# A change to a kernel

A Trainium2 kernel in raw Bass. Each change is traced through the code before it is run; then its result is given, and at the end why.

## The inputs

The reference program's inputs, by name, type and shape:

~~~text
x: float32 [32, 256, 256]
ctx_768: float32 [32, 77, 192]
g_xattn: float32 [1]
g_ffn: float32 [1]
L0_xattn_Wq: float32 [256, 256]
L0_xattn_bq: float32 [256]
L0_xattn_Wk: float32 [192, 256]
L0_xattn_bk: float32 [256]
L0_xattn_Wv: float32 [192, 256]
L0_xattn_bv: float32 [256]
L0_xattn_W1: float32 [256, 512]
L0_xattn_b1: float32 [512]
L0_xattn_W2: float32 [512, 256]
L0_xattn_b2: float32 [256]
L0_ffn_gate_W: float32 [256, 8]
L0_ffn_gate_b: float32 [8]
L0_ffn_expert_W: float32 [8, 256, 256]
L0_ffn_expert_b: float32 [8, 256]
~~~

## The kernel

This version passes the check below. Parts that the changes do not touch are left out, as marked.

~~~python
from contextlib import ExitStack
import concourse.bass as bass
from concourse import mybir
F32 = mybir.dt.float32
F32R = mybir.dt.float32r
F16 = mybir.dt.float16
ALU = mybir.AluOpType
ACT = mybir.ActivationFunctionType
AX = mybir.AxisListType
P = 128
B, N, D = 32, 256, 256
M, DT = 77, 192
MP = M + M % 2
H = 16
DH = D // H
HID = 2 * D
E = 8
T = N // P
KC = D // P
HC = HID // P
YC = 96
YK = DT // YC
SLOT = 64
SHIFT = 3 * DH
PAIRS = H // 2
DV = DH + 1
LN_EPS = 1e-5
EPS, W_THRES, TOP_K = 1e-4, 0.1, 2
SCALE = float(DH) ** -0.5
MAX_CHUNKS = [[(0, 6)], [(6, 2), (8, 4)], [(12, 4)]]
CONSTS = 7 + E + 12
POOL_LOW = (1, 3, 5)
VECTOR_LOW = (0, 2, 4, 6, 7)
QUAD = 32
GATE_OPS = 21
STEADY = 4
LAST = B - 2
def gated_block(nc, x, y, g_xattn, g_ffn, Wq, bq, Wk, bk, Wv, bv, W1, b1, W2, b2,
# ... lines 39 to 42 left out
    with ExitStack() as ctx:
        def sb(name, shape, dt=F32):
            return ctx.enter_context(nc.sbuf_tensor(name, shape, dt))
        def bank(name):
            return ctx.enter_context(nc.psum_tensor(name, [P, 512], F32))
        def sem(name):
            return ctx.enter_context(nc.semaphore(name))
# ... lines 50 to 70 left out
        tanh_g = sb("tanh_g", [P, 2])
# ... lines 72 to 80 left out
        xb = sb("xb", [P, 2, T, D])
# ... lines 82 to 98 left out
        RING = 4
# ... lines 100 to 106 left out
        h_hi, h_lo = sb("h_hi", [P, HC, N], F32R), sb("h_lo", [P, HC, N], F32R)
        x1 = sb("x1", [P, 2, T, D])
        stats2, mv2 = sb("stats2", [P, T, 6]), sb("mv2", [P, T, 2])
        ve2, rstd2 = sb("ve2", [P, T]), sb("rstd2", [P, T])
        xn2 = sb("xn2", [P, T, D])
        x2T_hi, x2T_lo = sb("x2T_hi", [P, 2, KC, N], F32R), sb("x2T_lo", [P, 2, KC, N], F32R)
        gs, gshift, gexp, geq, gnot, gs2, gsel2, gmask, gp, gw = (
            sb(n, [P, T, E]) for n in ("gs", "gshift", "gexp", "geq", "gnot", "gs2", "gsel2", "gmask", "gp", "gw"))
        gm1, gf1, gm2, gf2, gsum, grs, gtot, grt = (
            sb(n, [P, T]) for n in ("gm1", "gf1", "gm2", "gf2", "gsum", "grs", "gtot", "grt"))
        comb = sb("comb", [P, 2, T, E])
        comb_stack = sb("comb_stack", [P, T, 3, QUAD])
        comb_hi = sb("comb_hi", [P, T, E], F32R)
        combT = sb("combT", [3 * QUAD, N], F32R)
        gateT = sb("gateT", [E, N])
        acc = sb("acc", [P, 2, T, D])
        G = [bank("g0"), bank("g1")]
        (G_X, G_Y, G_GATE, G_KV, G_Q, G_HIGH, G_COMB, G_BIAS, G_O, G_UP_A, G_UP_B, G_KEYS, G_DOWN,
         G_QS_A, G_QS_B, G_X2) = G * 8
        S = [bank("s0"), bank("s1")]
        TT = [bank("t0"), bank("t1")]
        X = [bank("e0"), bank("e1")]
        first_loaded = sem("first_loaded")
        w_loaded = sem("w_loaded")
        consts_ready, waits_met = sem("consts_ready"), sem("waits_met")
        w_hi_ready, w_lo_ready = sem("w_hi_ready"), sem("w_lo_ready")
        eb_hi_ready, eb_ready = sem("eb_hi_ready"), sem("eb_ready")
        tanh_ready, b2g_ready = sem("tanh_ready"), sem("b2g_ready")
        x_loaded = [sem("x_loaded0"), sem("x_loaded1")]
        y_loaded = [sem("y_loaded0"), sem("y_loaded1")]
        stats1_done, mv1_done = sem("stats1_done"), sem("mv1_done")
        ve1_done, rstd1_done, xn_done = sem("ve1_done"), sem("rstd1_done"), sem("xn_done")
        xb_done = sem("xb_done")
        xT_in_psum, yT_in_psum = sem("xT_in_psum"), sem("yT_in_psum")
        xnT_hi_done, xnT_lo_done = sem("xnT_hi_done"), sem("xnT_lo_done")
        yT_hi_done, yT_lo_done = sem("yT_hi_done"), sem("yT_lo_done")
        kv_in_psum, q_in_psum = sem("kv_in_psum"), sem("q_in_psum")
# ... lines 144 to 146 left out
        q_hi_done, q_lo_done, q_stacked = sem("q_hi_done"), sem("q_lo_done"), sem("q_stacked")
        hiT_in_psum, qhT_done, khT_done = sem("hiT_in_psum"), sem("qhT_done"), sem("khT_done")
        k_block_done = sem("k_block_done")
        max_scores, max_taken = sem("max_scores"), sem("max_taken")
        max_hi_done, max_lo_done = sem("max_hi_done"), sem("max_lo_done")
        kz_in_psum, kz_done = sem("kz_in_psum"), sem("kz_done")
        qs_in_psum = sem("qs_in_psum")
        qsa_done, qsb_done = sem("qsa_done"), sem("qsb_done")
        scores_ready, exps_done = sem("scores_ready"), sem("exps_done")
# ... lines 156 to 159 left out
        h_in_psum, relu_done = sem("h_in_psum"), sem("relu_done")
        h_lo_done = sem("h_lo_done")
        mlp_in_psum, x1_done = sem("mlp_in_psum"), sem("x1_done")
        stats2_done, mv2_done = sem("stats2_done"), sem("mv2_done")
# ... lines 164 to 173 left out
        FIRST, WEIGHTS = 9, 10
        def at_least(eng, semaphore, value):
            if not isinstance(value, int) or value > 0:
                eng.wait_ge(semaphore, value)
        def apart(eng):
            eng.sem_inc(waits_met, 1)
        def row(pair, u, d):
            return pair + (u + d) // 2, (u + d) % 2, 2 * pair + u + d
        def run(eng, step):
            for s in range(STEADY):
                step(s // 2, s % 2, s)
            with eng.Fori(STEADY // 2, LAST // 2) as pair:
                for u in range(2):
                    step(pair, u, STEADY + u)
            for s in range(LAST, B + 3):
                step(s // 2, s % 2, s)
        def rows_to(count):
            return min(count, B) if isinstance(count, int) else count
        def has(s, d):
            return 0 <= s + d < B
        @block.sync
        def _(sp):
            for dst, src in [(wq_f[:], Wq.rearrange("(k p) n -> p k n", p=P)),
# ... lines 197 to 203 left out
                             (b2_rows[:], b2.partition_broadcast(P))]:
                sp.dma_start(dst, src).then_inc(first_loaded, 16)
            sp.wait_ge(consts_ready, CONSTS)
            for dst, src in [(w1_f[:], W1.rearrange("(k p) n -> p k n", p=P)),
# ... lines 208 to 212 left out
                             (eb_f[2 * QUAD:2 * QUAD + E, :], expert_b[:])]:
                sp.dma_start(dst, src).then_inc(w_loaded, 16)
            sp.dma_start(b1_cols[:], b1.rearrange("(c p) -> p c", p=P), allow_slow_non_contiguous=True).then_inc(w_loaded, 16)
            for k in range(KC):
# ... lines 217 to 221 left out
        def _(pool):
# ... lines 223 to 229 left out
            pool.affine_select(out=own_head[:], in_=own_head[:], compare_op=ALU.is_ge, fill=0.0, base=0,
                               pattern=[[-DH, PAIRS], [0, M]], channel_multiplier=1).then_inc(consts_ready, 1)
            pool.wait_ge(consts_ready, 6)
            pool.affine_select(out=own_head[:], in_=own_head[:], compare_op=ALU.is_ge, fill=0.0, base=DH - 1,
                               pattern=[[DH, PAIRS], [0, M]], channel_multiplier=-1).then_inc(consts_ready, 1)
            for e in range(E):
                pool.memset(rank[:, :, e:e + 1], float(E - e)).then_inc(consts_ready, 1)
# ... lines 237 to 246 left out
            pool.memset(v_hi[:, :, :, DH:DV], 1.0).then_inc(consts_ready, 1)
            pool.memset(v_lo[:, :, :, DH:DV], 0.0).then_inc(consts_ready, 1)
            pool.wait_ge(consts_ready, CONSTS)
            def first_norm_scale(b):
                pool.wait_ge(mv1_done, 2 * b + 2)
                pool.tensor_tensor(ve1[:], mv1[:, :, 1], ln_eps[:], ALU.add).then_inc(ve1_done, 1)
                pool.wait_ge(ve1_done, b + 1)
                at_least(pool, xn_done, 2 * b)
                pool.tensor_tensor(rstd1[:], ve1[:], minus_half[:], ALU.pow).then_inc(rstd1_done, 1)
            def second_norm_scale(b):
                pool.wait_ge(mv2_done, 2 * b + 2)
                pool.tensor_tensor(ve2[:], mv2[:, :, 1], ln_eps[:], ALU.add).then_inc(ve2_done, 1)
                pool.wait_ge(ve2_done, b + 1)
                pool.tensor_tensor(rstd2[:], ve2[:], minus_half[:], ALU.pow).then_inc(rstd2_done, 1)
            def x_with_bias(b, u):
                at_least(pool, x1_done, b - 1)
                pool.tensor_tensor(xb[:, u], x_sb[:, u], b2g_rows[:].unsqueeze(1).to_broadcast([P, T, D]),
                                   ALU.add).then_inc(xb_done, 1)
            def p_low(b, g):
                r = g % RING
                pool.wait_ge(exps_done, 16 * b + 2 * g + 2)
                pool.tensor_tensor(p_lo[:, r].rearrange("m h n -> m (h n)"), p_f[:, r, :],
                                   p_hi[:, r].rearrange("m h n -> m (h n)"), ALU.subtract).then_inc(p_lo_pool, 1)
            def k_rest(b):
                pool.wait_ge(k_hi_done, b + 1)
                at_least(pool, kz_in_psum, b)
                high = k_hi[:].rearrange("m (h d) -> m h d", h=H)
                pool.tensor_tensor(k_stack[:, :, DH:2 * DH], kv[:, 0:D].rearrange("m (h d) -> m h d", h=H),
                                   high, ALU.subtract).then_inc(k_split, 1)
                pool.tensor_copy(k_stack[:, :, 0:DH], high).then_inc(k_split, 1)
                pool.tensor_copy(k_stack[:, :, 2 * DH:3 * DH], high).then_inc(k_split, 1)
            def q_low(b):
                pool.wait_ge(q_hi_done, b + 1)
                at_least(pool, qs_in_psum, 2 * b)
                pool.tensor_tensor(q_stack[:, :, :, 2 * DH:3 * DH].rearrange("p t h d -> p (t h) d"),
                                   q[:].rearrange("p t (h d) -> p (t h) d", h=H),
                                   q_hi[:].rearrange("p t (h d) -> p (t h) d", h=H),
                                   ALU.subtract).then_inc(q_lo_done, 1)
            def stack_comb(b, u):
                pool.wait_ge(gate_op, GATE_OPS * b + GATE_OPS)
                at_least(pool, combT_in_psum, b)
                pool.tensor_tensor(comb_hi[:], comb[:, u], zeros[:], ALU.add).then_inc(comb_rounded, 1)
                pool.wait_ge(comb_rounded, b + 1)
                high = comb_hi[:].bitcast(F32)
                for i in range(2):
                    pool.tensor_tensor(comb_stack[:, :, i, 0:E], high, zeros[:], ALU.add).then_inc(comb_stacked, 1)
                pool.tensor_tensor(comb_stack[:, :, 2, 0:E], comb[:, u], high, ALU.subtract).then_inc(comb_stacked, 1)
            def v_parts(b, u):
                at_least(pool, av_done, 8 * (b - 1))
                v = kv[:, D:2 * D].rearrange("m (h d) -> m h d", h=H)
                apart(pool)
                pool.tensor_copy(v_hi[:, u, :, 0:DH], v).then_inc(v_split, 1)
                pool.wait_ge(v_split, 2 * b + 1)
                pool.tensor_tensor(v_lo[:, u, :, 0:DH], v, v_hi[:, u, :, 0:DH], ALU.subtract).then_inc(v_split, 1)
            def key_blocks(b):
                pool.wait_ge(khT_done, b + 1)
                at_least(pool, max_scores, 6 * b)
                for c in range(KC):
                    pool.tensor_tensor(k_block[:, c * PAIRS:(c + 1) * PAIRS, :], own_head[:],
                                       khT[:, c, :].unsqueeze(1).to_broadcast([P, PAIRS, M]),
                                       ALU.mult).then_inc(k_block_done, 1)
            pool.wait_ge(b2g_ready, 1)
            pool.wait_ge(x_loaded[0], 16)
# ... lines 310 to 335 left out
        def _(act):
            def load(pair, u, b):
                at_least(act, xn_done, 2 * (b - 1))
                at_least(act, xb_done, b - 1)
                act.dma_start(x_sb[:, u], x_pairs[pair, u]).then_inc(x_loaded[u], 16)
                at_least(act, yT_in_psum, b - 1)
                act.dma_start(y_sb[:, u], y_pairs[pair, u]).then_inc(y_loaded[u], 16)
            load(0, 0, 0)
            load(0, 1, 1)
            act.wait_ge(first_loaded, 16 * FIRST)
            act.activation(tanh_g[:], gates[:], ACT.Tanh).then_inc(tanh_ready, 1)
            for hi, full in ((wkv_hi, wkv_f), (wq_hi, wq_f)):
                act.activation(hi[:], full[:], ACT.Copy).then_inc(w_hi_ready, 1)
            def weights_high():
                act.wait_ge(w_loaded, 16 * WEIGHTS)
                for i in (0, 2):
                    act.activation(eb_stack[i * QUAD:(i + 1) * QUAD], eb_f[i * QUAD:(i + 1) * QUAD], ACT.Copy)\
                       .then_inc(eb_hi_ready, 1)
                for hi, full in ((w1_hi, w1_f), (w2_hi, w2_f), (gw_hi, gw_f), (we_hi, we_f)):
                    act.activation(hi[:], full[:], ACT.Copy).then_inc(w_hi_ready, 1)
            def xnT_high(b):
                act.wait_ge(xT_in_psum, b + 1)
                at_least(act, q_in_psum, b)
                act.activation(xnT_hi[:].rearrange("p k n -> p (k n)"), G_X[:], ACT.Copy).then_inc(xnT_hi_done, 1)
            def yT_high(b):
                act.wait_ge(yT_in_psum, b + 1)
                at_least(act, kv_in_psum, b)
                act.activation(yT_hi[:].rearrange("p k m -> p (k m)"), G_Y[0:YC, 0:YK * M], ACT.Copy).then_inc(yT_hi_done, 1)
            def gateT_copy(b):
                act.wait_ge(gateT_in_psum, b + 1)
                at_least(act, gate_in_psum, b)
                act.activation(gateT[:], G_GATE[0:E, 0:N], ACT.Identity, bias=gb_cols[:]).then_inc(gateT_done, 1)
            def combT_copy(b):
                act.wait_ge(combT_in_psum, b + 1)
                at_least(act, bias_in_psum, b)
                act.activation(combT[:], G_COMB[0:3 * QUAD, 0:N], ACT.Copy).then_inc(combT_done, 1)
            def exps(b, g):
                r = g % RING
                act.wait_ge(scores_ready, 8 * b + g + 1)
                at_least(act, av_done, 8 * b + g - RING + 1)
                act.activation(p_f[:, r, :], TT[g % 2][0:M, :], ACT.Exp, scale=SCALE).then_inc(exps_done, 1)
                act.activation(p_hi[:, r].rearrange("m h n -> m (h n)"), TT[g % 2][0:M, :], ACT.Exp,
                               scale=SCALE).then_inc(exps_done, 1)
            def k_high(b):
                act.wait_ge(kv_done, b + 1)
                at_least(act, hiT_in_psum, b)
                at_least(act, k_split, 3 * b)
                act.activation(k_hi[:], kv[:, 0:D], ACT.Copy).then_inc(k_hi_done, 1)
            def q_stack_high(b):
                act.wait_ge(q_hi_done, b + 1)
                at_least(act, qs_in_psum, 2 * b)
                act.activation(q_stack[:, :, :, 0:2 * DH].rearrange("p t h (c d) -> p (t h) c d", c=2),
                               q_hi[:].rearrange("p t (h d) -> p (t h) d", h=H).unsqueeze(2).to_broadcast([P, T * H, 2, DH]),
                               ACT.Copy).then_inc(q_stacked, 1)
            def highT_copies(b):
                act.wait_ge(hiT_in_psum, b + 1)
                at_least(act, k_block_done, 2 * b)
                at_least(act, max_scores, 6 * b)
                src = G_HIGH[:].bitcast(F16)
                act.activation(khT[:], src[:, KC * N:KC * (N + MP)].rearrange("p (k m) -> p k m", k=KC)[:, :, 0:M],
                               ACT.Copy).then_inc(khT_done, 1)
                act.activation(qhT[:].rearrange("p k n -> p (k n)"), src[:, 0:KC * N], ACT.Copy).then_inc(qhT_done, 1)
            def oT_high(b):
                act.wait_ge(oT_in_psum, b + 1)
                at_least(act, h_in_psum, 2 * b)
                act.activation(oT_hi[:].rearrange("p k n -> p (k n)"), G_O[:], ACT.Copy).then_inc(oT_hi_done, 1)
            def relus(b, c):
                act.wait_ge(h_in_psum, 2 * b + c + 1)
                at_least(act, h_lo_done, 2 * b)
                at_least(act, mlp_in_psum, b)
                for j in range(2):
                    for to in (h_hi, h_f):
                        act.activation(to[:, 2 * c + j, :], (G_UP_A, G_UP_B)[c][:, j * N:(j + 1) * N], ACT.Relu,
                                       bias=b1_cols[:, 2 * c + j:2 * c + j + 1]).then_inc(relu_done, 1)
            def kz_copies(b):
                act.wait_ge(kz_in_psum, b + 1)
                at_least(act, scores_ready, 8 * b)
                src = G_KEYS[:].bitcast(F16)[:, 0:PAIRS * MP].rearrange("p (j m) -> p j m", j=PAIRS)[:, :, 0:M]
                for e in range(2):
                    act.activation(kz[e * SLOT:(e + 1) * SLOT, :, e, :], src[e * SLOT:(e + 1) * SLOT],
                                   ACT.Copy).then_inc(kz_done, 1)
            def qs_copy_a(b):
                act.wait_ge(qs_in_psum, 2 * b + 1)
                act.activation(qsT[:, 0:4, :].rearrange("p j n -> p (j n)"), G_QS_A[:].bitcast(F16), ACT.Copy).then_inc(qsa_done, 1)
            def qs_copy_b(b):
                act.wait_ge(qs_in_psum, 2 * b + 2)
                act.activation(qsT[:, 4:8, :].rearrange("p j n -> p (j n)"), G_QS_B[:].bitcast(F16), ACT.Copy).then_inc(qsb_done, 1)
            def x2T_high(b, u):
                act.wait_ge(x2T_in_psum, b + 1)
                at_least(act, expert_in_psum, 8 * (b - 1))
                at_least(act, gateT_in_psum, b - 1)
                act.activation(x2T_hi[:, u].rearrange("p k n -> p (k n)"), G_X2[:], ACT.Copy).then_inc(x2T_hi_done, 1)
            def gate_exps(b):
                act.wait_ge(gate_op, GATE_OPS * b + 3)
                act.activation(gexp[:], gshift[:], ACT.Exp).then_inc(gate_exp, 1)
            def store(pair, u, b):
                act.wait_ge(expert_added, 16 * b + 16)
                act.dma_start(out_pairs[pair, u], acc[:, u]).then_inc(stored[u], 16)
# ... lines 434 to 488 left out
        def _(pe):
            pe.wait_ge(consts_ready, CONSTS)
            pe.wait_ge(w_lo_ready, 2)
            def split_product(out_ap, pairs):
                n = 3 * len(pairs)
                i = 0
                for s_hi, s_lo, m_hi, m_lo in pairs:
                    for a, c in ((s_lo, m_hi), (s_hi, m_lo), (s_hi, m_hi)):
                        mm = pe.matmul(out_ap, a, c, start=(i == 0), stop=(i == n - 1))
                        i += 1
                return mm
            def transposes_x(b, u):
                pe.wait_ge(xn_done, 2 * b + 2)
                at_least(pe, qsb_done, b)
                for k in range(KC):
                    for t in range(T):
                        mm = pe.transpose(G_X[:, k * N + t * P:k * N + (t + 1) * P], xn[:, t, k * P:(k + 1) * P], ident32[:])
                mm.then_inc(xT_in_psum, 1)
            def gate_scores(b, u):
                pe.wait_ge(x2T_lo_done, b + 1)
                pe.wait_ge(xnT_lo_done, rows_to(b + 3))
                mm = split_product(G_GATE[:, 0:N],
                                   [(gw_hi[:, k, :], gw_lo[:, k, :], x2T_hi[:, u, k, :], x2T_lo[:, u, k, :])
                                    for k in range(KC)])
                mm.then_inc(gateT_in_psum, 1)
            def gate_transposes(b):
                pe.wait_ge(gateT_done, b + 1)
                apart(pe)
                for t in range(T):
                    mm = pe.transpose(G_GATE[:, N + t * E:N + (t + 1) * E], gateT[:, t * P:(t + 1) * P], ident32[0:E, 0:E])
                mm.then_inc(gate_in_psum, 1)
            def transposes_y(pair, b, u):
                pe.wait_ge(y_loaded[u], 16 * (pair + 1))
                at_least(pe, qsa_done, b)
                at_least(pe, x2T_lo_done, b - 1)
                for k in range(YK):
                    mm = pe.transpose(G_Y[0:YC, k * M:(k + 1) * M], y_sb[:, u, k * YC:(k + 1) * YC], ident32[0:M, 0:M])
                mm.then_inc(yT_in_psum, 1)
            def scores(b, g):
                if g == 0:
                    pe.wait_ge(kz_done, 2 * b + 2)
                    pe.wait_ge(qsa_done, b + 1)
                    pe.wait_ge(qsb_done, b + 1)
                at_least(pe, exps_done, 2 * (8 * b + g - 1))
                for e in range(2):
                    mm = pe.matmul(TT[g % 2][0:M, e * N:(e + 1) * N], kz[:, g, e, :], qsT[:, g, :],
                                   start=True, stop=True)
                mm.then_inc(scores_ready, 1)
            def attend(b, u, g):
                if g == 0:
                    pe.wait_ge(v_split, 2 * b + 2)
                    pe.wait_ge(max_taken, 6 * b + 6)
                if g in VECTOR_LOW:
                    pe.wait_ge(p_lo_vector, len(VECTOR_LOW) * b + VECTOR_LOW.index(g) + 1)
                else:
                    pe.wait_ge(p_lo_pool, len(POOL_LOW) * b + POOL_LOW.index(g) + 1)
                r, half = g % RING, g // 4
                for e in range(2):
                    h = 2 * g + e
                    for t in range(T):
                        at = (t * (H // 2) + h % (H // 2)) * DV
                        hi, lo = p_hi[:, r, e, t * P:(t + 1) * P], p_lo[:, r, e, t * P:(t + 1) * P]
                        dst = S[half][:, at:at + DV]
                        pe.matmul(dst, lo, v_hi[:, u, h, :], start=True, stop=False)
                        pe.matmul(dst, hi, v_lo[:, u, h, :], start=False, stop=False)
                        mm = pe.matmul(dst, hi, v_hi[:, u, h, :], start=False, stop=True)
                mm.then_inc(av_done, 1)
            def combT_transposes(b, u):
                pe.wait_ge(comb_stacked, 3 * b + 3)
                at_least(pe, qsb_done, rows_to(b + 2))
                at_least(pe, q_done, rows_to(b + 3))
                for t in range(T):
                    mm = pe.transpose(G_COMB[0:3 * QUAD, t * P:(t + 1) * P],
                                      comb_stack[:, t].rearrange("p c e -> p (c e)"), ident32[:])
                mm.then_inc(combT_in_psum, 1)
            def expert_biases(b):
                pe.wait_ge(combT_done, b + 1)
                at_least(pe, qhT_done, rows_to(b + 3))
                for t in range(T):
                    mm = pe.matmul(G_BIAS[:, t * D:(t + 1) * D], combT[:, t * P:(t + 1) * P], eb_stack[:],
                                   start=True, stop=True)
                mm.then_inc(bias_in_psum, 1)
            def keys_values(b):
                pe.wait_ge(yT_lo_done, b + 1)
                mm = split_product(G_KV[0:M, :], [(yT_hi[:, k, :], yT_lo[:, k, :], wkv_hi[:, k, :], wkv_lo[:, k, :])
                                                  for k in range(YK)])
                mm.then_inc(kv_in_psum, 1)
            def queries(b):
                pe.wait_ge(xnT_lo_done, b + 1)
                at_least(pe, gate_op, GATE_OPS * (b - 2) + 1)
                for t in range(T):
                    rows = slice(t * P, (t + 1) * P)
                    mm = split_product(G_Q[:, t * D:(t + 1) * D],
                                       [(xnT_hi[:, k, rows], xnT_lo[:, k, rows], wq_hi[:, k, :], wq_lo[:, k, :])
                                        for k in range(KC)])
                mm.then_inc(q_in_psum, 1)
# ... lines 585 to 595 left out
            def scores_for_max(b, i):
                t, c = divmod(i, len(MAX_CHUNKS))
                if i == 0:
                    pe.wait_ge(qhT_done, b + 1)
                    pe.wait_ge(k_block_done, 2 * b + 1)
                if i == 1:
# ... lines 602 to 612 left out
            def output_transposes(b):
                pe.wait_ge(o_done, 4 * b + 4)
                at_least(pe, q_done, rows_to(b + 2))
                at_least(pe, combT_done, b)
                for k in range(KC):
                    for t in range(T):
                        mm = pe.transpose(G_O[:, k * N + t * P:k * N + (t + 1) * P], o[:, t, k * P:(k + 1) * P], ident32[:])
                mm.then_inc(oT_in_psum, 1)
            def mlp_up(b, c):
                pe.wait_ge(oT_lo_done, b + 1)
                if c == 0:
                    at_least(pe, acc_started, b)
                    at_least(pe, qhT_done, rows_to(b + 2))
                for j in range(2):
                    cols = slice((2 * c + j) * P, (2 * c + j + 1) * P)
                    mm = split_product((G_UP_A, G_UP_B)[c][:, j * N:(j + 1) * N],
                                       [(w1_hi[:, k, cols], w1_lo[:, k, cols], oT_hi[:, k, :], oT_lo[:, k, :])
                                        for k in range(KC)])
                mm.then_inc(h_in_psum, 1)
            def key_stack_transposes(b):
                pe.wait_ge(k_split, 3 * b + 3)
                at_least(pe, relu_done, 8 * (b - 1) + 4)
                pe.wait_ge(qhT_done, b + 1)
                dst = G_KEYS[:].bitcast(F16)
                for j in range(PAIRS):
                    mm = pe.transpose(dst[:, j * MP:j * MP + M], k_stack[:, 2 * j:2 * j + 2, :].rearrange("m h r -> m (h r)"),
                                      ident16[0:M, 0:M])
                mm.then_inc(kz_in_psum, 1)
            def mlp_down(b):
                pe.wait_ge(h_lo_done, 2 * b + 1)
                pe.wait_ge(relu_done, 8 * b + 8)
                for t in range(T):
                    rows = slice(t * P, (t + 1) * P)
                    for c in range(HC):
                        if t == 0 and c == HC // 2:
                            pe.wait_ge(h_lo_done, 2 * b + 2)
                        for i, (a, w) in enumerate(((h_lo, w2_hi), (h_hi, w2_lo), (h_hi, w2_hi))):
                            mm = pe.matmul(G_DOWN[:, t * D:(t + 1) * D], a[:, c, rows], w[:, c, :],
                                           start=(c == 0 and i == 0), stop=(c == HC - 1 and i == 2))
                mm.then_inc(mlp_in_psum, 1)
            def query_stack_transposes(b, c):
                if c == 0:
                    pe.wait_ge(q_lo_done, b + 1)
                    pe.wait_ge(q_stacked, b + 1)
                    pe.wait_ge(max_lo_done, b + 1)
                    pe.wait_ge(kz_done, 2 * b + 2)
                else:
                    at_least(pe, x1_done, b)
                    pe.wait_ge(q_done, b + 1)
                dst = (G_QS_A, G_QS_B)[c][:].bitcast(F16)
                for j in range(4):
                    for t in range(T):
                        mm = pe.transpose(dst[:, j * N + t * P:j * N + (t + 1) * P],
                                          q_stack[:, t, 8 * c + 2 * j:8 * c + 2 * j + 2, :].rearrange("p h r -> p (h r)"),
                                          ident16[:])
                mm.then_inc(qs_in_psum, 1)
            def second_norm_transposes(b):
                pe.wait_ge(xn2_done, 2 * b + 2)
                at_least(pe, qsa_done, rows_to(b + 2))
                for k in range(KC):
                    for t in range(T):
                        mm = pe.transpose(G_X2[:, k * N + t * P:k * N + (t + 1) * P], xn2[:, t, k * P:(k + 1) * P], ident32[:])
                mm.then_inc(x2T_in_psum, 1)
            def experts(b, u, i):
                t, c = i % T, i // T
                at_least(pe, expert_added, 16 * b + 2 * (i - 1))
                rows, cols = slice(t * P, (t + 1) * P), slice(c * 2 * D, (c + 1) * 2 * D)
                mm = split_product(X[i % 2][:],
                                   [(x2T_hi[:, u, k, rows], x2T_lo[:, u, k, rows], we_hi[:, k, cols], we_lo[:, k, cols])
                                    for k in range(KC)])
                mm.then_inc(expert_in_psum, 1)
            def step(pair, u, s):
                _, _, b = row(pair, u, 0)
                _, mu, m = row(pair, u, -1)
                _, eu, e = row(pair, u, -2)
                _, fu, f = row(pair, u, -3)
                front, mid, first, last = has(s, 0), has(s, -1), has(s, -2), has(s, -3)
                if front:
                    transposes_x(b, u)
                if mid:
                    scores(m, 0)
                    scores(m, 1)
                if first:
                    gate_scores(e, eu)
                if front:
                    transposes_y(pair, b, u)
                if last:
                    experts(f, fu, 4)
                if mid:
                    scores(m, 2)
                if first:
                    gate_transposes(e)
                if last:
                    experts(f, fu, 5)
                if mid:
                    attend(m, mu, 0)
                    scores(m, 3)
                if front:
                    keys_values(b)
                if mid:
                    attend(m, mu, 1)
                    scores(m, 4)
                if front:
                    queries(b)
                if mid:
                    attend(m, mu, 2)
                    scores(m, 5)
                if last:
# ... lines 721 to 780 left out
        def _(dve):
            dve.wait_ge(first_loaded, 16 * FIRST)
            dve.wait_ge(tanh_ready, 1)
            dve.tensor_scalar(b2g_rows[:], b2_rows[:], tanh_g[:, 0:1], None, ALU.mult).then_inc(b2g_ready, 1)
            dve.tensor_scalar(ffn_scale[:], tanh_g[:, 1:2], 1.0 / TOP_K, None, ALU.mult).then_inc(b2g_ready, 1)
            for i, (lo, hi, full) in enumerate(((wkv_lo, wkv_hi, wkv_f), (wq_lo, wq_hi, wq_f))):
                dve.wait_ge(w_hi_ready, i + 1)
# ... lines 788 to 790 left out
            def weights_low():
                dve.wait_ge(w_loaded, 16 * WEIGHTS)
                rows = slice(QUAD, 2 * QUAD)
                dve.tensor_copy(eb_stack[rows], eb_f[rows]).then_inc(eb_ready, 1)
                dve.wait_ge(eb_ready, 1)
                dve.tensor_tensor(eb_stack[rows], eb_f[rows], eb_stack[rows].bitcast(F32), ALU.subtract).then_inc(eb_ready, 1)
                for i, (lo, hi, full) in enumerate(((w1_lo, w1_hi, w1_f), (w2_lo, w2_hi, w2_f), (gw_lo, gw_hi, gw_f),
                                                    (we_lo, we_hi, we_f))):
                    dve.wait_ge(w_hi_ready, i + 3)
                    dve.tensor_tensor(lo[:], full[:], hi[:].bitcast(F32), ALU.subtract).then_inc(w_lo_ready, 1)
            def first_norm_stats(pair, b, u):
                dve.wait_ge(x_loaded[u], 16 * (pair + 1))
                for t in range(T):
                    dve.bn_stats(stats1[:, t, :], x_sb[:, u, t, :]).then_inc(stats1_done, 1)
                for t in range(T):
                    dve.wait_ge(stats1_done, 2 * b + t + 1)
                    apart(dve)
                    dve.bn_aggr(mv1[:, t, :], stats1[:, t, :]).then_inc(mv1_done, 1)
            def first_norm(b, u):
                dve.wait_ge(rstd1_done, b + 1)
                dve.wait_ge(mv1_done, 2 * b + 2)
                at_least(dve, xT_in_psum, b)
                for t in range(T):
                    dve.tensor_scalar(xn[:, t, :], x_sb[:, u, t, :], mv1[:, t, 0:1], rstd1[:, t:t + 1],
                                      ALU.subtract, ALU.mult).then_inc(xn_done, 1)
            def xnT_low(b):
                dve.wait_ge(xnT_hi_done, b + 1)
                dve.tensor_tensor(xnT_lo[:].rearrange("p k n -> p (k n)"), G_X[:],
                                  xnT_hi[:].bitcast(F32).rearrange("p k n -> p (k n)"), ALU.subtract).then_inc(xnT_lo_done, 1)
            def yT_low(b):
                dve.wait_ge(yT_hi_done, b + 1)
                dve.tensor_tensor(yT_lo[:].rearrange("p k m -> p (k m)"), G_Y[0:YC, 0:YK * M],
                                  yT_hi[:].bitcast(F32).rearrange("p k m -> p (k m)"), ALU.subtract).then_inc(yT_lo_done, 1)
            def p_low(b, g):
                r = g % RING
                dve.wait_ge(exps_done, 16 * b + 2 * g + 2)
                dve.tensor_tensor(p_lo[:, r].rearrange("m h n -> m (h n)"), p_f[:, r, :],
                                  p_hi[:, r].rearrange("m h n -> m (h n)"), ALU.subtract).then_inc(p_lo_vector, 1)
            def start_acc(pair, b, u):
                dve.wait_ge(bias_in_psum, b + 1)
                at_least(dve, stored[u], 16 * pair)
                dve.tensor_tensor(acc[:, u].rearrange("p t d -> p (t d)"), G_BIAS[:],
                                  x1[:, u].rearrange("p t d -> p (t d)"), ALU.add).then_inc(acc_started, 1)
            def add_experts(b, u, i):
                t, c = i % T, i // T
                dve.wait_ge(expert_in_psum, 8 * b + i + 1)
                if i < 2:
                    dve.wait_ge(acc_started, b + 1)
                for j in range(2):
                    if j == 1:
                        dve.wait_ge(expert_added, 16 * b + 2 * i + 1)
                    elif i >= 2:
                        dve.wait_ge(expert_added, 16 * b + 2 * i - 2)
                    dve.scalar_tensor_tensor(out=acc[:, u, t, :], in0=X[i % 2][:, j * D:(j + 1) * D],
                                             scalar=comb[:, u, t, 2 * c + j:2 * c + j + 1], in1=acc[:, u, t, :],
                                             op0=ALU.mult, op1=ALU.add).then_inc(expert_added, 1)
            def kv_with_bias(b):
                dve.wait_ge(kv_in_psum, b + 1)
                at_least(dve, k_split, 3 * b)
                at_least(dve, v_split, 2 * b)
                dve.tensor_tensor(kv[:], G_KV[0:M, :], bkv_rows[:], ALU.add).then_inc(kv_done, 1)
            def q_with_bias(b):
                dve.wait_ge(q_in_psum, b + 1)
                at_least(dve, q_lo_done, b)
                dve.tensor_tensor(q[:], G_Q[:].rearrange("p (t d) -> p t d", t=T),
                                  bq_rows[:].unsqueeze(1).to_broadcast([P, T, D]), ALU.add).then_inc(q_done, 1)
                dve.wait_ge(q_done, b + 1)
                at_least(dve, hiT_in_psum, b)
                at_least(dve, q_stacked, b)
                dve.tensor_copy(q_hi[:], q[:]).then_inc(q_hi_done, 1)
            def normalise(b, half):
                dve.wait_ge(av_done, 8 * b + 4 * half + 4)
                src = S[half][:, 0:T * (H // 2) * DV].rearrange("p (t h d) -> p t h d", t=T, h=H // 2)
                dve.reciprocal(rden[:, half], src[:, :, :, DH]).then_inc(rden_done, 1)
                dve.wait_ge(rden_done, 2 * b + half + 1)
                if half == 0:
                    at_least(dve, oT_in_psum, b)
                for t in range(T):
                    dve.tensor_tensor(o[:, t, half * P:(half + 1) * P].rearrange("p (h d) -> p h d", h=H // 2),
                                      src[:, t, :, 0:DH],
                                      rden[:, half, t, :].unsqueeze(2).to_broadcast([P, H // 2, DH]),
                                      ALU.mult).then_inc(o_done, 1)
            def take_max(b, i):
                t, c = divmod(i, len(MAX_CHUNKS))
                h, n = MAX_CHUNKS[c][0][0], sum(k for _, k in MAX_CHUNKS[c])
                dve.wait_ge(max_scores, 6 * b + i + 1)
                if i == 0:
                    at_least(dve, max_lo_done, b)
                dve.tensor_reduce(row_max[:, t, h:h + n], S[i % 2][:, 0:n * M].rearrange("p (h m) -> p h m", h=n),
                                  AX.X, ALU.max).then_inc(max_taken, 1)
            def stack_max(b):
                dve.wait_ge(max_taken, 6 * b + 6)
                at_least(dve, qs_in_psum, 2 * b)
                flat = q_stack[:].rearrange("p t h r -> p (t h) r")
                mx = row_max[:].rearrange("p t h -> p (t h)")
                dve.tensor_copy(flat[:, :, SHIFT], mx).then_inc(max_hi_done, 1)
                dve.wait_ge(max_hi_done, b + 1)
                dve.tensor_tensor(flat[:, :, SHIFT + 1], mx, flat[:, :, SHIFT], ALU.subtract).then_inc(max_lo_done, 1)
            def oT_low(b):
                dve.wait_ge(oT_hi_done, b + 1)
                dve.tensor_tensor(oT_lo[:].rearrange("p k n -> p (k n)"), G_O[:],
                                  oT_hi[:].bitcast(F32).rearrange("p k n -> p (k n)"), ALU.subtract).then_inc(oT_lo_done, 1)
            def h_low(b, c):
                dve.wait_ge(relu_done, 8 * b + 4 * c + 4)
                part = slice(2 * c, 2 * c + 2)
                dve.tensor_tensor(h_lo[:, part, :], h_f[:, part, :], h_hi[:, part, :].bitcast(F32),
                                  ALU.subtract).then_inc(h_lo_done, 1)
            def add_mlp(b, u):
                dve.wait_ge(mlp_in_psum, b + 1)
                dve.wait_ge(xb_done, b + 1)
                dve.scalar_tensor_tensor(out=x1[:, u].rearrange("p t d -> p (t d)"), in0=G_DOWN[:], scalar=tanh_g[:, 0:1],
                                         in1=xb[:, u].rearrange("p t d -> p (t d)"), op0=ALU.mult, op1=ALU.add)\
                   .then_inc(x1_done, 1)
            def second_norm_stats(b, u):
                dve.wait_ge(x1_done, b + 1)
                for t in range(T):
                    dve.bn_stats(stats2[:, t, :], x1[:, u, t, :]).then_inc(stats2_done, 1)
                for t in range(T):
                    dve.wait_ge(stats2_done, 2 * b + t + 1)
                    apart(dve)
                    dve.bn_aggr(mv2[:, t, :], stats2[:, t, :]).then_inc(mv2_done, 1)
            def second_norm(b, u):
                dve.wait_ge(rstd2_done, b + 1)
                for t in range(T):
                    dve.tensor_scalar(xn2[:, t, :], x1[:, u, t, :], mv2[:, t, 0:1], rstd2[:, t:t + 1],
                                      ALU.subtract, ALU.mult).then_inc(xn2_done, 1)
            def x2T_low(b, u):
                dve.wait_ge(x2T_hi_done, b + 1)
                dve.tensor_tensor(x2T_lo[:, u].rearrange("p k n -> p (k n)"), G_X2[:],
                                  x2T_hi[:, u].bitcast(F32).rearrange("p k n -> p (k n)"), ALU.subtract).then_inc(x2T_lo_done, 1)
            def link(b, k, ins):
                ins.then_inc(gate_op, 1)
                dve.wait_ge(gate_op, GATE_OPS * b + k)
            def wide(a):
                return a[:].unsqueeze(2).to_broadcast([P, T, E])
            def gate_logits(b):
                dve.wait_ge(gate_in_psum, b + 1)
                link(b, 1, dve.tensor_scalar(gs[:], G_GATE[:, N:N + T * E].rearrange("p (t e) -> p t e", t=T), EPS, None,
                                             ALU.max))
                link(b, 2, dve.tensor_reduce(gm1[:], gs[:], AX.X, ALU.max))
                link(b, 3, dve.tensor_tensor(gshift[:], gs[:], wide(gm1), ALU.subtract))
            def gate_best(b):
                link(b, 4, dve.tensor_tensor(geq[:], gs[:], wide(gm1), ALU.is_equal))
                link(b, 5, dve.tensor_tensor(geq[:], geq[:], rank[:], ALU.mult))
                link(b, 6, dve.tensor_reduce(gf1[:], geq[:], AX.X, ALU.max))
                link(b, 7, dve.tensor_tensor(gnot[:], rank[:], wide(gf1), ALU.not_equal))
                link(b, 8, dve.tensor_tensor(gs2[:], gs[:], gnot[:], ALU.mult))
                link(b, 9, dve.tensor_reduce(gm2[:], gs2[:], AX.X, ALU.max))
            def gate_second(b):
                link(b, 10, dve.tensor_tensor(geq[:], gs2[:], wide(gm2), ALU.is_equal))
                link(b, 11, dve.tensor_tensor(geq[:], geq[:], rank[:], ALU.mult))
                link(b, 12, dve.tensor_reduce(gf2[:], geq[:], AX.X, ALU.max))
                link(b, 13, dve.tensor_tensor(gsel2[:], rank[:], wide(gf2), ALU.is_equal))
                link(b, 14, dve.scalar_tensor_tensor(out=gmask[:], in0=gsel2[:], scalar=1.0, in1=gnot[:],
                                                     op0=ALU.add, op1=ALU.subtract))
            def gate_weights(b, u):
                dve.wait_ge(gate_exp, b + 1)
                link(b, 15, dve.tensor_reduce(gsum[:], gexp[:], AX.X, ALU.add))
                link(b, 16, dve.reciprocal(grs[:], gsum[:]))
                link(b, 17, dve.tensor_tensor(gp[:], gexp[:], wide(grs), ALU.mult))
                link(b, 18, dve.scalar_tensor_tensor(out=gw[:], in0=gp[:], scalar=W_THRES, in1=gmask[:],
                                                     op0=ALU.max, op1=ALU.mult))
                link(b, 19, dve.tensor_reduce(gtot[:], gw[:], AX.X, ALU.add))
                link(b, 20, dve.reciprocal(grt[:], gtot[:]))
                link(b, 21, dve.scalar_tensor_tensor(out=comb[:, u], in0=gw[:], scalar=ffn_scale[:, 0:1], in1=wide(grt),
                                                     op0=ALU.mult, op1=ALU.mult))
            def step(pair, u, s):
                _, _, b = row(pair, u, 0)
                _, mu, m = row(pair, u, -1)
                e_pair, eu, e = row(pair, u, -2)
                _, fu, f = row(pair, u, -3)
                n_pair, nu, n = row(pair, u, 1)
                front, mid, first, last = has(s, 0), has(s, -1), has(s, -2), has(s, -3)
                if front:
                    xnT_low(b)
                if mid:
                    p_low(m, 0)
                if front:
                    yT_low(b)
                if first:
                    gate_logits(e)
                if last:
                    add_experts(f, fu, 4)
                if first:
                    gate_best(e)
                if mid:
                    p_low(m, 2)
                if last:
                    add_experts(f, fu, 5)
                if front:
                    kv_with_bias(b)
                if first:
                    gate_second(e)
                if front:
                    q_with_bias(b)
                if mid:
                    p_low(m, 4)
                if last:
                    add_experts(f, fu, 6)
                if mid:
                    p_low(m, 6)
                    p_low(m, 7)
                    normalise(m, 0)
                if first:
                    gate_weights(e, eu)
                if last:
                    add_experts(f, fu, 7)
                if mid:
                    normalise(m, 1)
                if front:
                    take_max(b, 0)
                if first:
                    start_acc(e_pair, e, eu)
                if front:
                    take_max(b, 1)
                if mid:
                    oT_low(m)
                if has(s, 1):
                    first_norm_stats(n_pair, n, nu)
                if front:
                    take_max(b, 2)
                if first:
                    add_experts(e, eu, 0)
                if front:
                    take_max(b, 3)
                if mid:
                    h_low(m, 0)
                if front:
                    take_max(b, 4)
                if mid:
                    h_low(m, 1)
                if first:
                    add_experts(e, eu, 1)
                if front:
                    take_max(b, 5)
                    stack_max(b)
                if has(s, 1):
                    first_norm(n, nu)
                if mid:
                    add_mlp(m, mu)
                    second_norm_stats(m, mu)
                if first:
                    add_experts(e, eu, 2)
                if mid:
                    second_norm(m, mu)
                if first:
                    add_experts(e, eu, 3)
                if mid:
                    x2T_low(m, mu)
                if s == 0:
                    weights_low()
            first_norm_stats(0, 0, 0)
            first_norm(0, 0)
            run(dve, step)
_INS = ['x', 'ctx_768', 'g_xattn', 'g_ffn', 'L0_xattn_Wq', 'L0_xattn_bq', 'L0_xattn_Wk', 'L0_xattn_bk',
        'L0_xattn_Wv', 'L0_xattn_bv', 'L0_xattn_W1', 'L0_xattn_b1', 'L0_xattn_W2', 'L0_xattn_b2',
        'L0_ffn_gate_W', 'L0_ffn_gate_b', 'L0_ffn_expert_W', 'L0_ffn_expert_b']
def kernel(**inputs):
# ... lines 1049 to 1053 left out
    for name in _INS:
        a = np.ascontiguousarray(inputs[name])
        arrays[f"in_{name}"] = a
        args.append(nc.dram_tensor(f"in_{name}", a.shape, mybir.dt.from_np(a.dtype), kind="ExternalInput").ap())
    args.append(nc.dram_tensor("out", (B, N, D), F32, kind="ExternalOutput").ap())
# ... lines 1059 to 1061 left out
~~~

## The check

Each version is built for the chip and then run in the instruction-level simulator with its race detector on. The run must end, and the outputs must be finite and agree with the reference within bounds. A version can fail by a data race, a semaphore race, a deadlock, NaN or inf, wrong values, a read of memory that it has not written, or a refusal by the build. The simulator fills memory that was never written with NaN and refuses most reads of bytes that still belong to an earlier tile.

## Change 1, to the kernel above

~~~diff
--- before.py
+++ after.py
@@ -121,10 +121,11 @@
         gateT = sb("gateT", [E, N])
         acc = sb("acc", [P, 2, T, D])
         G = [bank("g0"), bank("g1")]
-        (G_X, G_Y, G_GATE, G_KV, G_Q, G_HIGH, G_COMB, G_BIAS, G_O, G_UP_A, G_UP_B, G_KEYS, G_DOWN,
-         G_QS_A, G_QS_B, G_X2) = G * 8
+        (G_X, G_Y, G_GATE, G_KV, G_Q, G_HIGH, G_COMB, G_BIAS, G_O, G_UP_A, G_UP_B,
+         G_QS_A, G_QS_B, G_X2) = G * 7
         S = [bank("s0"), bank("s1")]
         TT = [bank("t0"), bank("t1")]
+        T_KEYS, T_DOWN = TT[1], TT
         X = [bank("e0"), bank("e1")]
         first_loaded = sem("first_loaded")
         w_loaded = sem("w_loaded")
@@ -259,7 +260,7 @@
                 pool.wait_ge(ve2_done, b + 1)
                 pool.tensor_tensor(rstd2[:], ve2[:], minus_half[:], ALU.pow).then_inc(rstd2_done, 1)
             def x_with_bias(b, u):
-                at_least(pool, x1_done, b - 1)
+                at_least(pool, x1_done, 2 * (b - 1))
                 pool.tensor_tensor(xb[:, u], x_sb[:, u], b2g_rows[:].unsqueeze(1).to_broadcast([P, T, D]),
                                    ALU.add).then_inc(xb_done, 1)
             def p_low(b, g):
@@ -402,7 +403,7 @@
             def relus(b, c):
                 act.wait_ge(h_in_psum, 2 * b + c + 1)
                 at_least(act, h_lo_done, 2 * b)
-                at_least(act, mlp_in_psum, b)
+                at_least(act, mlp_in_psum, 2 * b)
                 for j in range(2):
                     for to in (h_hi, h_f):
                         act.activation(to[:, 2 * c + j, :], (G_UP_A, G_UP_B)[c][:, j * N:(j + 1) * N], ACT.Relu,
@@ -410,7 +411,7 @@
             def kz_copies(b):
                 act.wait_ge(kz_in_psum, b + 1)
                 at_least(act, scores_ready, 8 * b)
-                src = G_KEYS[:].bitcast(F16)[:, 0:PAIRS * MP].rearrange("p (j m) -> p j m", j=PAIRS)[:, :, 0:M]
+                src = T_KEYS[:].bitcast(F16)[:, 0:PAIRS * MP].rearrange("p (j m) -> p j m", j=PAIRS)[:, :, 0:M]
                 for e in range(2):
                     act.activation(kz[e * SLOT:(e + 1) * SLOT, :, e, :], src[e * SLOT:(e + 1) * SLOT],
                                    ACT.Copy).then_inc(kz_done, 1)
@@ -529,6 +530,8 @@
                     pe.wait_ge(kz_done, 2 * b + 2)
                     pe.wait_ge(qsa_done, b + 1)
                     pe.wait_ge(qsb_done, b + 1)
+                if g < 2:
+                    at_least(pe, x1_done, 2 * b - 1 + g)
                 at_least(pe, exps_done, 2 * (8 * b + g - 1))
                 for e in range(2):
                     mm = pe.matmul(TT[g % 2][0:M, e * N:(e + 1) * N], kz[:, g, e, :], qsT[:, g, :],
@@ -631,9 +634,8 @@
                 mm.then_inc(h_in_psum, 1)
             def key_stack_transposes(b):
                 pe.wait_ge(k_split, 3 * b + 3)
-                at_least(pe, relu_done, 8 * (b - 1) + 4)
-                pe.wait_ge(qhT_done, b + 1)
-                dst = G_KEYS[:].bitcast(F16)
+                at_least(pe, exps_done, 16 * b)
+                dst = T_KEYS[:].bitcast(F16)
                 for j in range(PAIRS):
                     mm = pe.transpose(dst[:, j * MP:j * MP + M], k_stack[:, 2 * j:2 * j + 2, :].rearrange("m h r -> m (h r)"),
                                       ident16[0:M, 0:M])
@@ -641,23 +643,26 @@
             def mlp_down(b):
                 pe.wait_ge(h_lo_done, 2 * b + 1)
                 pe.wait_ge(relu_done, 8 * b + 8)
+                pe.wait_ge(exps_done, 16 * b + 16)
+                pe.wait_ge(kz_done, 2 * rows_to(b + 2))
                 for t in range(T):
                     rows = slice(t * P, (t + 1) * P)
                     for c in range(HC):
                         if t == 0 and c == HC // 2:
                             pe.wait_ge(h_lo_done, 2 * b + 2)
                         for i, (a, w) in enumerate(((h_lo, w2_hi), (h_hi, w2_lo), (h_hi, w2_hi))):
-                            mm = pe.matmul(G_DOWN[:, t * D:(t + 1) * D], a[:, c, rows], w[:, c, :],
+                            mm = pe.matmul(T_DOWN[t][:, 0:D], a[:, c, rows], w[:, c, :],
                                            start=(c == 0 and i == 0), stop=(c == HC - 1 and i == 2))
-                mm.then_inc(mlp_in_psum, 1)
+                    mm.then_inc(mlp_in_psum, 1)
             def query_stack_transposes(b, c):
                 if c == 0:
                     pe.wait_ge(q_lo_done, b + 1)
                     pe.wait_ge(q_stacked, b + 1)
                     pe.wait_ge(max_lo_done, b + 1)
-                    pe.wait_ge(kz_done, 2 * b + 2)
+                    pe.wait_ge(qhT_done, b + 1)
+                    at_least(pe, relu_done, 8 * (b - 1) + 4)
                 else:
-                    at_least(pe, x1_done, b)
+                    at_least(pe, relu_done, 8 * b)
                     pe.wait_ge(q_done, b + 1)
                 dst = (G_QS_A, G_QS_B)[c][:].bitcast(F16)
                 for j in range(4):
@@ -692,12 +697,12 @@
                 if mid:
                     scores(m, 0)
                     scores(m, 1)
-                if first:
-                    gate_scores(e, eu)
-                if front:
-                    transposes_y(pair, b, u)
                 if last:
                     experts(f, fu, 4)
+                if first:
+                    gate_scores(e, eu)
+                if front:
+                    transposes_y(pair, b, u)
                 if mid:
                     scores(m, 2)
                 if first:
@@ -895,16 +900,15 @@
                 part = slice(2 * c, 2 * c + 2)
                 dve.tensor_tensor(h_lo[:, part, :], h_f[:, part, :], h_hi[:, part, :].bitcast(F32),
                                   ALU.subtract).then_inc(h_lo_done, 1)
-            def add_mlp(b, u):
-                dve.wait_ge(mlp_in_psum, b + 1)
-                dve.wait_ge(xb_done, b + 1)
-                dve.scalar_tensor_tensor(out=x1[:, u].rearrange("p t d -> p (t d)"), in0=G_DOWN[:], scalar=tanh_g[:, 0:1],
-                                         in1=xb[:, u].rearrange("p t d -> p (t d)"), op0=ALU.mult, op1=ALU.add)\
-                   .then_inc(x1_done, 1)
-            def second_norm_stats(b, u):
-                dve.wait_ge(x1_done, b + 1)
-                for t in range(T):
-                    dve.bn_stats(stats2[:, t, :], x1[:, u, t, :]).then_inc(stats2_done, 1)
+            def add_mlp(b, u, t):
+                dve.wait_ge(mlp_in_psum, 2 * b + t + 1)
+                if t == 0:
+                    dve.wait_ge(xb_done, b + 1)
+                dve.scalar_tensor_tensor(out=x1[:, u, t, :], in0=T_DOWN[t][:, 0:D], scalar=tanh_g[:, 0:1],
+                                         in1=xb[:, u, t, :], op0=ALU.mult, op1=ALU.add).then_inc(x1_done, 1)
+                dve.wait_ge(x1_done, 2 * b + t + 1)
+                dve.bn_stats(stats2[:, t, :], x1[:, u, t, :]).then_inc(stats2_done, 1)
+            def second_norm_stats(b):
                 for t in range(T):
                     dve.wait_ge(stats2_done, 2 * b + t + 1)
                     apart(dve)
@@ -967,10 +971,10 @@
                     p_low(m, 0)
                 if front:
                     yT_low(b)
-                if first:
-                    gate_logits(e)
                 if last:
                     add_experts(f, fu, 4)
+                if first:
+                    gate_logits(e)
                 if first:
                     gate_best(e)
                 if mid:
@@ -985,14 +989,15 @@
                     q_with_bias(b)
                 if mid:
                     p_low(m, 4)
+                if first:
+                    gate_weights(e, eu)
+                if mid:
+                    p_low(m, 6)
                 if last:
                     add_experts(f, fu, 6)
                 if mid:
-                    p_low(m, 6)
                     p_low(m, 7)
                     normalise(m, 0)
-                if first:
-                    gate_weights(e, eu)
                 if last:
                     add_experts(f, fu, 7)
                 if mid:
@@ -1027,8 +1032,9 @@
                 if has(s, 1):
                     first_norm(n, nu)
                 if mid:
-                    add_mlp(m, mu)
-                    second_norm_stats(m, mu)
+                    add_mlp(m, mu, 0)
+                    add_mlp(m, mu, 1)
+                    second_norm_stats(m)
                 if first:
                     add_experts(e, eu, 2)
                 if mid:
~~~

### Trace

1. The hunks in order.
 - PSUM names: `G * 8` becomes `G * 7`; `G_KEYS` and `G_DOWN` go; `T_KEYS = TT[1]`, `T_DOWN = TT`.
 - `x_with_bias`: `x1_done` threshold becomes `2 * (b - 1)`.
 - `relus`: `mlp_in_psum` threshold becomes `2 * b`.
 - `kz_copies`: source is now bank t1.
 - `scores`: for g < 2, a wait on `x1_done`.
 - `key_stack_transposes`: waits on `relu_done` and `qhT_done` give way to `exps_done, 16 * b`; destination t1.
 - `mlp_down`: waits on `exps_done` and `kz_done` added; output in t0/t1; one increment per t.
 - `query_stack_transposes`: c = 0 swaps `kz_done` for `qhT_done` and `relu_done`; c = 1 swaps `x1_done` for `relu_done, 8 * b`.
 - PE `step`: `experts(f, fu, 4)` moves ahead of `gate_scores`.
 - DVE: `add_mlp` and `bn_stats` split per t; in `step`, `gate_logits`, `gate_weights` and `add_experts(f, fu, 6)` move.

2. Names to banks. Fourteen names alternate: X g0, Y g1, GATE g0, KV g1, Q g0, HIGH g1, COMB g0, BIAS g1, O g0, UP_A g1, UP_B g0, QS_A g1, QS_B g0, X2 g1. Two adjacent names left, so every remaining name keeps its bank.

3. Counts. `x1_done` now rises by 2 per row, all on DVE. `x_with_bias(b)` overwrites the `xb` slot of b-2, whose second read brings `x1_done` to 2(b-1): exact. `mlp_in_psum` is 2b once row b-1 is finished, which `relus(b)` needs before rewriting `h_hi`. `add_mlp(b, u, t)` waits 2b+t+1. In `mlp_down`, `mm.then_inc` sits inside the t loop, giving 2b+1 then 2b+2. The Trainium skill states that matmuls complete in program order, so the first increment does mean t = 0 is complete. Each changed semaphore is raised by one engine only.

4. Bank t0. `scores(b, 0)` follows `mlp_down(b-1)` t = 0, read by `add_mlp(b-1, ., 0)`, which brings `x1_done` to 2b-1. The wait is `2 * b - 1 + g` = 2b-1. For b = 0 it is -1 and is skipped; b = 1 gives 1; b = 31 gives 61. In the other direction `mlp_down(b)` waits `exps_done, 16 * b + 16`, all exps of row b.

5. Bank t1. In step s = b the users are scores(b-1, odd g), keys(b), down(b-1) t = 1, then scores(b, 1) in the next step.
 - Keys over old scores: `exps_done, 16 * b` covers row b-1.
 - Keys over down(b-2): `scores(b-1, 1)` already waited on PE for `x1_done` 2(b-1).
 - Down over keys: `kz_done, 2 * rows_to(b + 2)`; for m = b-1 that is 2b+2, both `kz_copies` of row b. For m = 31, `rows_to(33)` is 32 and the wait is 64, the final count.
 - Scores over down: `scores(b, 1)` waits 2b. Scores over keys: `kz_done, 2 * b + 2`.
 Does DVE read t0 while PE fills t1? Yes, but those are different banks, which the Trainium skill's PSUM page measures as clean.

6. Accumulation and extents. Each half of `T_DOWN` starts with `start=(c == 0 and i == 0)` in its own bank and fills 256 columns on 128 partitions, exactly what `add_mlp` reads. Keys use 8*78 = 624 fp16 slots of 1024; the columns read are `0:M` of each slot, the ones written. `add_mlp` has one PSUM operand, and its in1 is SBUF: legal for VectorE.

7. Bank g1 without KEYS. QS_A(b) follows HIGH(b), whose last ACT read raises `qhT_done` to b+1, and UP_A(b-1), whose relus bring `relu_done` to 8(b-1)+4. Both are now waited on at c = 0. X2(m) waits `qsa_done` for row m+1. At the tail, X2(31) follows UP_A(31), and `xn2_done` descends from `mlp_down(31)`, which waited for all its relus.

8. Bank g0 without DOWN. QS_B(b) follows UP_B(b-1), read until `relu_done` 8b: the new wait. In step 33, `gate_scores(31)` follows UP_B(31); `x2T_lo_done` 32 descends through `x1_done` from `relu_done`, so the bank is free. In step 32, `scores(31, 0)` has already waited `qsb_done` 32 before GATE.

9. Does a removed wait protect something other than a bank? The old `kz_done` before QS_A implied `scores_ready` 8b through `kz_copies`, hence that `qsT` of row b-1 was no longer read when `qs_copy_a(b)` overwrites it. The scores of b-1 precede the transposes of b on PE, and matmuls complete in order, so `qs_in_psum` still implies it. `kz_done` itself is waited on before `scores(b, 0)` reads `kz`.

10. Is there a cycle through `mlp_down`'s new `kz_done` wait? It needs `key_stack_transposes(m+1)` ahead of `mlp_down(m)` on PE. That part of `step` is left out and unmoved by the diff; the bank list, which apart from Y and GATE follows use order, put KEYS before DOWN. `kz_copies` on ACT needs `kz_in_psum` and older scores, nothing of `mlp_down`. ACT's own order is left out too; formerly `second_norm_transposes` already needed `qsa_done`, behind QS_A and so behind `kz_done`, so `x2T_high(m)` has to come after the key copies.

11. Moved experts. `experts(f, 4)` waits `expert_added` 16f+6, reached by `add_experts(f, 2)` in the previous DVE step. So `gate_scores` and `transposes_y` behind it cannot be held for ever by this step's DVE work. DVE's `add_experts(f, 4)` needs only that product. `experts(f, 6)` and `(f, 7)` need 16f+10 and 16f+12, from i = 4 and 5, both before the moved i = 6. `experts(e, 0)` needs 16f+14, from i = 6; the DVE now reaches that after `p_low(m, 6)`, needing `exps(m, 6)` and thus `attend(m, 2)`. The hidden PE lines fix where `experts(e, 0)` stands.

12. `gate_weights` before `p_low(m, 6)`: can `gate_exp` be blocked by the later p_low? `gate_exps(e)` needs `gate_op` 3, done much earlier. If ACT puts it behind `exps(m, 7)`, that needs `av_done` 8m+4 and the scores of g = 7, themselves behind at most `attend(m, 4)` in the visible pattern. `p_low(m, 4)` precedes `gate_weights`. So the exps do not close a cycle; only an ACT instruction depending on attends 6 or 7 placed before `gate_exps` could, and its place is left out.

13. Data under that move. `comb[:, eu]` was last read by `add_experts(e-2, 7)`; the `add_experts(f, 4)` ahead waits `expert_added` 16f+6, past all of e-2. The pool's read of that slot precedes `combT`, the bias and `start_acc(e-2)`, which DVE waited on. The `link` counts stay 1 to 21 in order.

14. The split norm. `add_mlp` raises `x1_done`, then waits 2b+t+1 before `bn_stats` of the same half. `second_norm_stats` still waits `stats2_done` 2b+t+1 before each `bn_aggr`. Reuse of `stats2` is covered because `second_norm(b-1)` waited `rstd2_done`, raised by pool after `mv2_done` 2b. The `xb_done` wait at t = 0 holds for t = 1 on the same queue. `x1[:, u]` of b-2 was consumed by `start_acc(b-2)`, covered through `mlp_up`'s `acc_started`.

15. Weighing. No fault follows from the printed lines. The riskiest access is `mlp_down` writing t1 over the key transposes, closed by `pe.wait_ge(kz_done, 2 * rows_to(b + 2))`; the remaining risk is a hang from the hidden PE and ACT orders in steps 10 to 12. The forecast is a pass.

Verdict before the run: it passes the check (chance of passing: 83 in 100).

### Result

The version passed the check.

## Why change 1 passed

A near version failed with a data race:

~~~text
PsumBankConflict: PSUM bank conflict (core 0): DVE READ(g0) and the earlier PE WRITE(g0) both use PSUM bank 0, partitions 0-31, and nothing orders them: the earlier instruction is PE instruction #272 and engine DVE is only synchronized with PE instructions through #260.
Prior Instruction I-1732 :  PE Matmult out=[dt.float32@g0_set+256:[[512, 128], [1, 256]]] in=[dt.float32r@w2_hi_set+768:[[1024, 128], [1, 256]], dt.float32r@h_hi_set+896:[[1024, 128], [1, 128]]] start_tensor_calc=False stop_tensor_calc=True tile_size=(128, 128) tile_position=(0, 0)  update:S[mlp_in_psum]++1
[cut]
~~~

From that version to this one (the hunks that bear on the fault; 5 others are left out):

~~~diff
--- before.py
+++ after.py
@@ -122,8 +122,9 @@
         acc = sb("acc", [P, 2, T, D])
         G = [bank("g0"), bank("g1")]
-        (G_X, G_Y, G_GATE, G_KV, G_Q, G_HIGH, G_COMB, G_BIAS, G_O, G_UP_A, G_UP_B, G_KEYS, G_DOWN,
-         G_QS_A, G_QS_B, G_X2) = G * 8
+        (G_X, G_Y, G_GATE, G_KV, G_Q, G_HIGH, G_COMB, G_BIAS, G_O, G_UP_A, G_UP_B,
+         G_QS_A, G_QS_B, G_X2) = G * 7
         S = [bank("s0"), bank("s1")]
         TT = [bank("t0"), bank("t1")]
+        T_KEYS, T_DOWN = TT[1], TT
         X = [bank("e0"), bank("e1")]
         first_loaded = sem("first_loaded")
@@ -648,5 +652,5 @@
                             pe.wait_ge(h_lo_done, 2 * b + 2)
                         for i, (a, w) in enumerate(((h_lo, w2_hi), (h_hi, w2_lo), (h_hi, w2_hi))):
-                            mm = pe.matmul(G_DOWN[:, t * D:(t + 1) * D], a[:, c, rows], w[:, c, :],
+                            mm = pe.matmul(T_DOWN[t][:, 0:D], a[:, c, rows], w[:, c, :],
                                            start=(c == 0 and i == 0), stop=(c == HC - 1 and i == 2))
                     mm.then_inc(mlp_in_psum, 1)
@@ -900,5 +905,5 @@
                 if t == 0:
                     dve.wait_ge(xb_done, b + 1)
-                dve.scalar_tensor_tensor(out=x1[:, u, t, :], in0=G_DOWN[:, t * D:(t + 1) * D], scalar=tanh_g[:, 0:1],
+                dve.scalar_tensor_tensor(out=x1[:, u, t, :], in0=T_DOWN[t][:, 0:D], scalar=tanh_g[:, 0:1],
                                          in1=xb[:, u, t, :], op0=ALU.mult, op1=ALU.add).then_inc(x1_done, 1)
                 dve.wait_ge(x1_done, 2 * b + t + 1)
~~~

The easiest place to break is the early hand-over in `mlp_down`. `mm.then_inc(mlp_in_psum, 1)` now sits inside the t loop, so `add_mlp(b, u, 0)` can pass its `2 * b + t + 1` wait while PE still writes t = 1. `T_DOWN[t][:, 0:D]` keeps this right: t = 0 is in t0 and t = 1 in t1.

The near version handed over per t but kept both halves in `G_DOWN`, which its list of names places in g0. Its message names PE #272, the `w2_hi` by `h_hi` matmul to `g0_set+256` that increments `mlp_in_psum`: the last of t = 1. DVE was synchronized only through #260. The 12 instructions #261 to #272 match one half, HC = 4 chunks times 3 products, so #260 is likely the last matmul of t = 0. The reader is likely `add_mlp` t = 0; its id is cut.

The rule is in the message (bank 0, partitions 0-31, nothing orders them) and on the Trainium skill's PSUM page: two engines on one bank and quadrant collide even at disjoint columns. The kernel before the change also used one bank, but a single increment after both halves protected its single read.

Reuse of t0 and t1 is ordered by the `x1_done`, `exps_done` and `kz_done` waits; dropping any of these was not run.

The trace in hindsight. Step 5 decided it, asking whether DVE reads t0 while PE fills t1 and closing that with separate banks; step 3 had placed the increment inside the t loop. Step 15 ranked the key transposes in t1 as the riskiest access, while the near version's run failed on the hand-over between the halves.

The "only" of step 12 is too strong: by the printed code an ACT `store` of row f, which waits for `add_experts(f, 7)` behind `gate_weights` on DVE, would also close a cycle if it stood before `gate_exps(e)`. Recounted: 61 for `scores(31, 0)`, 64 for the last `kz_done` wait, 624 of 1024 fp16 slots, 16f+14 for `experts(e, 0)`.

Steps 10 to 12 rested on left-out PE and ACT order, step 10 partly on a guess from the bank list. The pass settles that no hang occurs in the simulated run; it settles nothing about the chip.

To carry over. When a PSUM result is handed over in parts by earlier increments, check that the part being read and the part still being written lie in different banks (or quadrants); disjoint columns of one bank are not enough.
